# A change to a kernel

A Trainium2 kernel in raw Bass. Each change is traced through the code before it is run; then its result is given, and at the end why.

## The inputs

From the reference program:

~~~python
kernel_name = 'mk_xattn_ffn_d1_seqx_r4_8a6e81'
~~~

The reference program's inputs, by name, type and shape:

~~~text
x: float32 [16, 256, 256]
ctx_768: float32 [16, 77, 192]
L0_xattn_Wq: float32 [256, 512]
L0_xattn_Wk: float32 [192, 512]
L0_xattn_Wv: float32 [192, 512]
L0_xattn_Wo: float32 [512, 256]
L0_xattn_bo: float32 [256]
L0_ffn_wqkv: float32 [2, 256, 1536]
L0_ffn_q_scale: float32 [2, 64]
L0_ffn_k_scale: float32 [2, 64]
L0_ffn_wo: float32 [2, 512, 256]
L0_ffn_ln_g: float32 [2, 256]
L0_ffn_ln_b: float32 [2, 256]
L0_ffn_w1: float32 [2, 256, 1364]
L0_ffn_b1: float32 [2, 1364]
L0_ffn_w2: float32 [2, 682, 256]
L0_ffn_b2: float32 [2, 256]
~~~

## The kernel

This version passes the check below. Parts that the changes do not touch are left out, as marked.

~~~python
from contextlib import ExitStack
import numpy as np
import concourse.bass as bass
from concourse import mybir
F32 = mybir.dt.float32
F32R = mybir.dt.float32r
ALU = mybir.AluOpType
ACT = mybir.ActivationFunctionType
AX = mybir.AxisListType
P = 128
SEQS, T, D = 16, 256, 256
NT = T // P
KC = D // P
HEADS, DH = 8, 64
INNER = HEADS * DH
IC = INNER // P
CTX, CD = 77, 192
LAYERS = 2
ITEMS = LAYERS * SEQS
HID = int(D * 4 * 2 / 3)
FC = -(-HID // P)
TAIL = HID - (FC - 1) * P
TAIL_G = 64
W1C = 2 * (FC - 1) + 1
QKV = 3 * INNER
# ... lines 26 to 33 left out
WEIGHT = {name: n + 1 for n, name in enumerate(
    ["xq", "xo", "wo0", "w20", "qkv0", "w10", "qkv1", "wo1", "w11", "w21"])}
def rope_tables():
# ... lines 37 to 40 left out
    scale = (base[None, :] ** power[:, None]).astype(np.float32)
# ... lines 42 to 54 left out
def at(n, per, k):
    if isinstance(n, int):
        return n * per + k
    i, c = n
    return i * (2 * per) + (c * per + k)
def of_parity(n):
    return 16 * (n // 2 + 1) if isinstance(n, int) else n[0] * 16 + 16 * (n[1] // 2 + 1)
def plus(n, d):
    return n + d if isinstance(n, int) else (n[0], n[1] + d)
# ... lines 64 to 67 left out
def build(nc, x, ctx_in, xwq, xwk, xwv, xwo, xbo, wqkv, qsc, ksc, wo, lng, lnb, w1, b1, w2, b2, rope, mask, ident, out):
    ctx = ExitStack()
    with ctx:
        def sb(name, shape, dt=F32, where=ctx):
            return where.enter_context(nc.sbuf_tensor(name, shape, dt))
        def sem(name):
            return ctx.enter_context(nc.semaphore(name))
        y_dram = nc.dram_tensor("y_state", (SEQS, P, NT, D), F32, kind="Internal").ap()
        x1_dram = nc.dram_tensor("x1_state", (SEQS, P, NT, D), F32, kind="Internal").ap()
        pb = ctx.enter_context(nc.psum_tensor("pb", [P, 8, 512], F32))
# ... lines 78 to 85 left out
        b1_t = sb("b1_t", [P, LAYERS, 2, FC])
        lng_t = sb("lng_t", [P, LAYERS, KC])
        lnb_t = sb("lnb_t", [P, LAYERS, KC])
# ... lines 89 to 92 left out
        w1_hi = sb("w1_hi", [P, KC, W1C, P], F32R)
        w1_lo = sb("w1_lo", [P, KC, W1C, P], F32R)
        w2_hi = sb("w2_hi", [P, FC, D], F32R)
        w2_lo = sb("w2_lo", [P, FC, D], F32R)
        raw_a = sb("raw_a", [P, KC * QKV])
# ... lines 98 to 132 left out
        L = ctx.enter_context(ExitStack())
# ... lines 134 to 153 left out
        h_n = sb("h_n", [P, NT, D], where=L)
        h_hi = sb("h_hi", [P, KC, T], F32R, L)
        h_lo = sb("h_lo", [P, KC, T], F32R, L)
# ... lines 157 to 162 left out
        x_cur = sb("x_cur", [P, NT, D], where=L)
# ... lines 164 to 167 left out
        id_in, const_in = sem("id_in"), sem("const_in")
        raw_a_in, raw_b_in = sem("raw_a_in"), sem("raw_b_in")
        w_hi, w_lo = sem("w_hi"), sem("w_lo")
        const_made = sem("const_made")
        zero_made = sem("zero_made")
        x_load, c_load = [sem(f"x_load{u}") for u in range(2)], [sem(f"c_load{u}") for u in range(2)]
        x_bst, x_bmv = sem("x_bst"), sem("x_bmv")
        x_eps, x_rst = sem("x_eps"), sem("x_rst")
        x_norm = sem("x_norm")
        x_bias = sem("x_bias")
        x_tr, c_tr = sem("x_tr"), sem("c_tr")
        x_thi, x_tlo = sem("x_thi"), sem("x_tlo")
        c_cp = sem("c_cp")
        x_pq, x_pk, x_pv = sem("x_pq"), sem("x_pk"), sem("x_pv")
        x_cq, x_ck, x_cv = sem("x_cq"), sem("x_ck"), sem("x_cv")
        x_s, x_max, x_exp, x_rec, x_pn = sem("x_s"), sem("x_max"), sem("x_exp"), sem("x_rec"), sem("x_pn")
        x_ptr, x_ptc, x_av = sem("x_ptr"), sem("x_ptc"), sem("x_av")
        x_ohi, x_olo, x_wo = sem("x_ohi"), sem("x_olo"), sem("x_wo")
        x_res1, y_bst, y_bmv, y_eps, y_rst, y_norm = [sem(n) for n in (
            "x_res1", "y_bst", "y_bmv", "y_eps", "y_rst", "y_norm")]
        x1_store, y_store = sem("x1_store"), sem("y_store")
        stats_seen, scores_seen = sem("stats_seen"), sem("scores_seen")
        cur_load, res_load, orig_load, x2_store = [sem(n) for n in (
            "cur_load", "res_load", "orig_load", "x2_store")]
        pe_down, dve_down = sem("pe_down"), sem("dve_down")
        pe_xt, act_xhi, dve_xlo = sem("pe_xt"), sem("act_xhi"), sem("dve_xlo")
        pe_qkv, act_sq, act_v = sem("pe_qkv"), sem("act_sq"), sem("act_v")
        dve_ss, dve_cl, dve_rope = sem("dve_ss"), sem("dve_cl"), sem("dve_rope")
        pool_inv, pool_sum, pool_qk = sem("pool_inv"), sem("pool_sum"), sem("pool_qk")
        pe_qkt, act_qkt = sem("pe_qkt"), sem("act_qkt")
        pe_s, dve_max, act_exp, dve_rec, dve_pn = sem("pe_s"), sem("dve_max"), sem("act_exp"), sem("dve_rec"), sem("dve_pn")
# ... lines 199 to 205 stand in the diff
        x_rows = x.rearrange("s (t p) d -> s p t d", p=P)
        out_rows = out.rearrange("s (t p) d -> s p t d", p=P)
        def one(t, n):
            return t[bass.ds(n, 1)].rearrange("o p t d -> p (o t) d")
# ... lines 210 to 217 left out
        def x_roles(g):
            whole = isinstance(g, int)
            a = None if whole and g >= SEQS else g
            b = None if whole and not 1 <= g <= SEQS else plus(g, -1)
            d = None if whole and g < 2 else plus(g, -2)
            return a, b, d, (g if whole else g[1]) % 2
# ... lines 224 to 236 left out
        def l_roles(g):
            a = g if not isinstance(g, int) or g < ITEMS else None
            b = plus(g, -1) if not isinstance(g, int) or 1 <= g <= ITEMS else None
            c = plus(g, -2) if not isinstance(g, int) or 2 <= g <= ITEMS + 1 else None
            d = plus(g, -3) if not isinstance(g, int) or g >= 3 else None
            return a, b, c, d, (g if isinstance(g, int) else g[1]) % 2
        def has_next(a):
            return a is not None and not (isinstance(a, int) and a == ITEMS - 1)
        QKV_PLACE = {(0, 0): 1, (0, 1): 2, (0, 2): 3, (1, 0): 4, (1, 2): 5, (1, 1): 6}
        W1_BANK = [4, 0, 1, 2, 4, 0]
        S_BANK = [3, 4, 3, 4, 3, 4]
        PT_BANK = [5, 7, 5, 7, 5, 2]
        QT_BANK = [5, 4, 1, 2]
        def heads_of(u):
            return range(u // 2 * 4 + u % 2, u // 2 * 4 + 4, 2) if u < 4 else range(u % 2, HEADS, 2)
        def layer_of(n, layer):
            return n // SEQS if isinstance(n, int) else layer
        def seq_of(n, layer):
            return n % SEQS if isinstance(n, int) else n[0] * 2 + (n[1] - layer * SEQS)
# ... lines 256 to 262 stand in the diff
            nonlocal CONSTS
            def load_x(n):
                par = (n if isinstance(n, int) else n[1]) % 2
                sp.dma_start(x_in[:, par], one(x_rows, index(n))).then_inc(x_load[par], 16)
                sp.dma_start(c_in[0:CTX, par, 0:CD],
                             ctx_in[bass.ds(index(n), 1)].rearrange("o s d -> s (o d)")).then_inc(c_load[par], 16)
            sp.wait_ge(zero_made, 1)
            load_x(0)
            sp.dma_start(ones_at[:], ident).then_inc(id_in, 16)
            sp.dma_start(raw_a[:, 0:KC * INNER].rearrange("p (c n) -> p c n", c=KC),
                         xwq.rearrange("(c p) n -> p c n", p=P)).then_inc(raw_a_in, 16)
            sp.dma_start(raw_a[:, KC * INNER:KC * INNER + IC * D].rearrange("p (c n) -> p c n", c=IC),
                         xwo.rearrange("(c p) n -> p c n", p=P)).then_inc(raw_a_in, 16)
# ... lines 276 to 283 left out
            for layer in range(LAYERS):
                consts.append((b2_t[:, layer], b2[layer].partition_broadcast(P)))
                consts.append((b1_t[:, layer], b1[layer]))
                consts.append((lng_t[:, layer], lng[layer]))
                consts.append((lnb_t[:, layer], lnb[layer]))
# ... lines 289 to 293 left out
            for dst, src in consts:
                sp.dma_start(dst, src).then_inc(const_in, 16)
            CONSTS = 16 * len(consts)
# ... lines 297 to 304 left out
            def load_w1(layer):
                sp.dma_start(raw_a[:, 0:KC * W1C * P].rearrange("p (c n) -> p c n", c=KC),
                             w1[layer].rearrange("(c p) n -> p c n", p=P)).then_inc(raw_a_in, 16)
            load_b(0)
            def run_x(g):
                a, b, d, par = x_roles(g)
                if d is not None:
                    sp.wait_ge(x_res1, at(d, 1, 1))
                    sp.dma_start(one(x1_dram, index(d)), x1_x[:]).then_inc(x1_store, 16)
                    sp.wait_ge(y_norm, at(d, 1, 1))
                    sp.dma_start(one(y_dram, index(d)), y_x[:]).then_inc(y_store, 16)
                if not isinstance(g, int) or g < SEQS - 2:
                    sp.wait_ge(x_norm, at(a, 1, 1))
                    sp.wait_ge(x_bias, at(a, 1, 1))
                    sp.wait_ge(c_tr, at(a, 1, 1))
                    load_x(plus(a, 2))
                if isinstance(g, int) and g == 0:
                    sp.wait_ge(w_lo, WEIGHT["xo"])
                    load_qkv(0)
                if isinstance(g, int) and g == 1:
                    sp.wait_ge(w_lo, WEIGHT["qkv0"])
                    load_w1(0)
                    load_b(1)
                if isinstance(g, int) and g == SEQS - 1:
                    sp.wait_ge(y_store, 16 * (SEQS - 2))
                    sp.dma_start(x_cur[:], one(y_dram, 0)).then_inc(cur_load, 16)
                    sp.dma_start(x_res[:], one(y_dram, 0)).then_inc(res_load, 16)
                    sp.wait_ge(w_lo, WEIGHT["w10"])
# ... lines 333 to 335 left out
            with sp.Fori(1, SEQS // 2 - 2) as i:
                for u in range(2):
                    run_x((i, u + 1))
            for g in range(SEQS - 3, SEQS + 2):
                run_x(g)
            sp.wait_ge(x1_store, 16 * SEQS)
# ... lines 342 to 347 stand in the diff
                        sp.dma_start(x_res[:], one(y_dram, seq_of(b, layer))).then_inc(res_load, 16)
                if d is not None:
                    if layer_of(d, layer) == LAYERS - 1:
                        sp.wait_ge(dve_out, at(plus(d, -SEQS), 1, 1))
                        dst = out_rows
                    else:
                        sp.wait_ge(dve_x2, at(d, 1, 1))
                        dst = y_dram
# ... lines 356 to 364 stand in the diff
                    load_w1(1)
            l_iterations(sp, run_l, between)
            sp.wait_ge(x2_store, 16 * ITEMS)
        @block.tensor
        def _(pe):
            def bank(b):
                return pb[:, b]
            def split_product(dst, pairs):
                for n, (s_hi, s_lo, m_hi, m_lo) in enumerate(pairs):
                    for k, (s, m) in enumerate(((s_hi, m_hi), (s_hi, m_lo), (s_lo, m_hi))):
                        mm = pe.matmul(dst, s, m, start=(n == 0 and k == 0),
                                       stop=(n == len(pairs) - 1 and k == 2))
                return mm
            def turn_x(n):
                pe.wait_ge(cur_load, at(n, 16, 16))
                for c in range(KC):
                    for t in range(NT):
# ... lines 382 to 387 stand in the diff
                    for t in range(NT):
                        mm = pe.transpose(pb[:, 0, c * T + t * P:c * T + t * P + P], xn[:, t, c * P:c * P + P], id_f)
                mm.then_inc(x_tr, 1)
                pe.wait_ge(c_load[par], of_parity(a))
                for c in range(2):
                    mm = pe.transpose(pb[:, 1, c * P:c * P + CTX], c_in[0:CTX, par, c * P:c * P + P],
                                      id_f[0:CTX, 0:CTX])
                mm.then_inc(c_tr, 1)
            def x_scores(b, par, t):
# ... lines 397 to 401 left out
                for k in range(4):
                    for odd in range(2):
                        r = odd * DH
                        mm = pe.matmul(pb[:, 2 + odd, k * P:k * P + CTX], xq_t[r:r + DH, par, k, t * P:t * P + P],
                                       xk_t[r:r + DH, par, k, :], start=True, stop=True)
                        if k == 3:
                            mm.then_inc(x_s, 1)
            def x_probs(b, u):
# ... lines 410 to 412 left out
                for k in range(4):
                    mm = pe.transpose(pb[0:CTX, u % 2, k * P:k * P + P], x_p[:, u, k, :], id_f)
                mm.then_inc(x_ptr, 1)
            def x_values(b, par, t):
# ... lines 417 to 419 left out
                for k in range(4):
                    for odd in range(2):
                        h = 2 * k + odd
                        r, col = odd * DH, (k % 2) * T + t * P
                        mm = pe.matmul(pb[r:r + DH, 6 + k // 2, col:col + P], x_v[0:CTX, par, h * DH:h * DH + DH],
                                       x_pt[0:CTX, 2 * t + odd, k, :], start=True, stop=True)
                mm.then_inc(x_av, 1)
            def x_out(a, d):
# ... lines 428 to 433 left out
                for t in range(NT):
                    rows = slice(t * P, t * P + P)
                    mm = split_product(pb[:, 1, t * D:t * D + D],
# ... lines 437 to 439 left out
            def x_queries(a):
                pe.wait_ge(x_thi, at(a, 1, 1))
                pe.wait_ge(x_tlo, at(a, 1, 1))
                for c in range(IC):
                    cols = slice(c * P, c * P + P)
                    mm = split_product(pb[:, 4 + c // 2, (c % 2) * T:(c % 2) * T + T],
# ... lines 446 to 449 left out
            def x_keys_values(a):
# ... lines 451 to 453 left out
                for c in range(IC):
                    for k in range(2):
                        mm = pe.matmul(pb[:, 6, c * P:c * P + CTX], xk_w[:, k, c * P:c * P + P], c_t[:, k, :],
                                       start=(k == 0), stop=(k == 1))
                mm.then_inc(x_pk, 1)
                for k in range(2):
                    mm = pe.matmul(pb[0:CTX, 7, :], c_t[:, k, :], xv_w[:, k, :], start=(k == 0), stop=(k == 1))
                mm.then_inc(x_pv, 1)
            def run_x(g):
                a, b, d, par = x_roles(g)
                was = 1 - par
                if isinstance(g, int) and g == 0:
                    x_turn(0, 0)
                    pe.wait_ge(w_lo, WEIGHT["xq"])
# ... lines 468 to 483 left out
                if b is not None:
# ... lines 485 to 487 left out
                        pe.wait_ge(x_ck, at(a, 1, 1))
                        pe.wait_ge(x_cv, at(a, 1, 1))
                    for t in range(NT):
# ... lines 491 to 496 stand in the diff
                b = QKV_BANK[t, part]
                if (t, part) == (0, 0):
                    pe.wait_ge(act_xhi, at(a, 1, 1))
# ... lines 500 to 502 left out
                elif t == 0:
                    if isinstance(a, int) and a == 0:
                        pe.wait_ge(x_res1, SEQS)
                    else:
                        pe.wait_ge(act_qkt, at(plus(a, -1), 4, 3 if part == 1 else 4))
# ... lines 508 to 511 left out
                cols = slice(part * INNER, part * INNER + INNER)
                mm = split_product(bank(b), [(xt_hi[:, c * T + t * P:c * T + t * P + P],
                                              xt_lo[:, c * T + t * P:c * T + t * P + P],
                                              wqkv_hi[:, c, cols], wqkv_lo[:, c, cols]) for c in range(KC)])
                mm.then_inc(pe_qkv, 1)
            def shift_down(c):
                pe.wait_ge(dve_x1, at(c, 1, 1))
# ... lines 519 to 524 stand in the diff
                    pe.wait_ge(dve_max, at(b, UNITS, 5))
                for k in range(KC):
                    for t in range(NT):
                        mm = pe.transpose(pb[:, 3, k * T + t * P:k * T + t * P + P], h_n[:, t, k * P:k * P + P], id_f)
                mm.then_inc(pe_ht, 1)
            def hidden(a, b, c, m):
# ... lines 531 to 537 stand in the diff
                if m == 1 and a is not None:
                    pe.wait_ge(dve_rope, at(a, NT, NT))
                if m == 3 and b is not None:
                    pe.wait_ge(act_pt, at(b, UNITS, UNITS))
                if m >= 4:
                    pe.wait_ge(dve_hg, at(c, FC, m - 3))
                for part in range(2 if m < FC - 1 else 1):
                    n = 2 * m + part
                    mm = split_product(pb[:, W1_BANK[m], part * T:part * T + T],
                                       [(w1_hi[:, k, n], w1_lo[:, k, n], h_hi[:, k], h_lo[:, k]) for k in range(KC)])
                mm.then_inc(pe_w1, 1)
            def scores(b, j):
# ... lines 550 to 555 left out
                q_cols = slice(P, T) if win1 else slice(0, P)
                heads = 512 // keys
                for k in range(heads):
                    for u in (2 * j, 2 * j + 1):
                        h = heads_of(u)[k]
                        ch, r = h // 2, (h % 2) * DH
                        mm = pe.matmul(pb[:, S_BANK[u], k * keys:k * keys + keys], qk_t[r:r + DH, 0, ch, q_cols],
                                       qk_t[r:r + DH, 1, ch, 0:keys], start=True, stop=True)
                        if k == heads - 1:
                            mm.then_inc(pe_s, 1)
            def turn_p(a, b, d, u):
# ... lines 567 to 573 left out
                for k in range(4):
                    mm = pe.transpose(pb[:, PT_BANK[u], k * P:k * P + P], p_t[:, u % 4, k * P:k * P + P], id_f)
                mm.then_inc(pe_pt, 1)
            def weigh(b, c, par, j):
# ... lines 578 to 582 left out
                for k in range(2 if j < 2 else 4):
                    for t in range(NT if j < 2 else 1):
                        for u in (2 * j, 2 * j + 1):
# ... lines 586 to 588 left out
                            mm = pe.matmul(pb[r:r + DH, 6 + h // 4, col:col + P], v_t[:, par, t, h * DH:h * DH + DH],
                                           pt_t[:, u % 4, piece * P:piece * P + P],
                                           start=(t == 0), stop=(t == NT - 1 or j == 2))
                mm.then_inc(pe_av, 1)
            def feed(c, d, k):
                if k == 0:
                    if isinstance(d, int) and d == SEQS:
                        pe.wait_ge(w_lo, WEIGHT["w21"])
# ... lines 597 to 600 left out
                for t in range(NT):
                    rows = slice(t * P, t * P + P)
                    for j, (s, m) in enumerate(((hg_hi, w2_hi), (hg_hi, w2_lo), (hg_lo, w2_hi))):
                        mm = pe.matmul(pb[:, 7, t * D:t * D + D], s[:, k, rows], m[:, k],
                                       start=(k == 0 and j == 0 and t == 0), stop=(k == FC - 1 and j == 2 and t == NT - 1))
                if k == FC - 1:
                    mm.then_inc(pe_w2, 1)
            def out_product(c, half):
                pe.wait_ge(dve_olo, at(c, 2, half + 1))
                if half == 0 and isinstance(c, int) and c == SEQS:
                    pe.wait_ge(w_lo, WEIGHT["wo1"])
                for t in range(NT):
                    rows = slice(t * P, t * P + P)
                    for k in (2 * half, 2 * half + 1):
                        for j, (s, m) in enumerate(((o_hi, wo_hi), (o_hi, wo_lo), (o_lo, wo_hi))):
                            mm = pe.matmul(pb[:, 6, t * D:t * D + D], s[:, k, rows], m[:, k],
                                           start=(k == 0 and j == 0 and t == 0), stop=(k == IC - 1 and j == 2 and t == NT - 1))
                if half:
# ... lines 619 to 625 stand in the diff
            def turn_qk(a, b, c, k):
                if k == 0:
                    pe.wait_ge(pool_qk, at(a, NT, NT))
                elif k == 1 and c is not None:
# ... lines 630 to 634 left out
                for j in range(2):
                    for t in range(NT):
                        col = (2 * k + j) * P
                        mm = pe.transpose(pb[:, QT_BANK[k], j * T + t * P:j * T + t * P + P],
                                          r_cos[:, t, col:col + P], id_f)
                mm.then_inc(pe_qkt, 1)
# ... lines 641 to 706 left out
            def between(g):
                if g == 0:
                    pe.wait_ge(w_lo, WEIGHT["w10"])
                elif g == SEQS:
                    pe.wait_ge(w_lo, WEIGHT["qkv1"])
            l_iterations(pe, run_l, between)
        @block.scalar
        def _(act):
            def split_hi(name, src, dst):
                nc.scalar.activation(dst, src, ACT.Copy).then_inc(w_hi, 1)
# ... lines 717 to 722 stand in the diff
                if g == 1:
                    act.wait_ge(raw_a_in, 48)
                    cols = slice(m * INNER, m * INNER + INNER)
                    e = nc.scalar.activation(wqkv_hi[:, :, cols], raw_a[:].rearrange("p (c n) -> p c n", c=KC)[:, :, cols],
# ... lines 727 to 735 stand in the diff
                act.wait_ge(x_tr, at(a, 1, 1))
                nc.scalar.activation(xn_hi[:].rearrange("p c t -> p (c t)"), pb[:, 0], ACT.Copy).then_inc(x_thi, 1)
                act.wait_ge(c_tr, at(a, 1, 1))
                nc.scalar.activation(c_t[:], pb[:, 1, 0:2 * P].rearrange("p (c n) -> p c n", c=2)[:, :, 0:CTX],
                                     ACT.Copy).then_inc(c_cp, 1)
            def x_exps(b, u):
                act.wait_ge(x_max, at(b, XUNITS, u + 1))
                if later(b):
                    act.wait_ge(x_ptr, at(plus(b, -1), XUNITS, u + 1))
                for k in range(4):
                    e = nc.scalar.activation(x_p[:, u, k, :], pb[:, 2 + u % 2, k * P:k * P + CTX], ACT.Exp,
                                             bias=x_nm[:, u, k:k + 1], scale=1.0, accum_out=x_sum[:, u, k:k + 1])
                e.then_inc(x_exp, 1)
            def x_probs_copy(b, u):
                act.wait_ge(x_ptr, at(b, XUNITS, u + 1))
                nc.scalar.activation(x_pt[0:CTX, u].rearrange("p k n -> p (k n)"), pb[0:CTX, u % 2],
                                     ACT.Copy).then_inc(x_ptc, 1)
            def run_x(g):
# ... lines 754 to 760 left out
                if a is not None:
                    for k in range(2):
                        act.wait_ge(x_pq, at(a, 2, k + 1))
                        nc.scalar.activation(xq_t[:, par, 2 * k:2 * k + 2].rearrange("p c t -> p (c t)"), pb[:, 4 + k],
                                             ACT.Copy, scale=DH ** -0.5).then_inc(x_cq, 1)
# ... lines 766 to 773 left out
                if a is not None:
                    act.wait_ge(x_pk, at(a, 1, 1))
                    nc.scalar.activation(xk_t[:, par], pb[:, 6].rearrange("p (c n) -> p c n", c=IC)[:, :, 0:CTX],
                                         ACT.Copy).then_inc(x_ck, 1)
                    act.wait_ge(x_pv, at(a, 1, 1))
                    nc.scalar.activation(x_v[0:CTX, par], pb[0:CTX, 7], ACT.Copy).then_inc(x_cv, 1)
                if b is not None:
# ... lines 781 to 783 left out
                    for k in range(2):
                        nc.scalar.activation(xo_hi_t[:, 2 * k:2 * k + 2].rearrange("p c t -> p (c t)"), pb[:, 6 + k],
                                             ACT.Copy).then_inc(x_ohi, 1)
                if a is not None and not (isinstance(a, int) and a == SEQS - 1):
                    x_turned(plus(a, 1))
                if isinstance(g, int) and g == 0:
                    act.wait_ge(raw_b_in, 32)
                    split_hi("wo0", raw_b[:, 0:IC * D].rearrange("p (c n) -> p c n", c=IC), wo_hi[:])
                    split_hi("w20", raw_b[:, IC * D:].rearrange("p (c n) -> p c n", c=FC), w2_hi[:])
            x_iterations(act, run_x)
            def x_hi(n):
                act.wait_ge(pe_xt, at(n, 1, 1))
                dst = shifted(xt_hi)
                nc.scalar.activation(dst, pb[:, 3].rearrange("p (c t) -> p c t", c=KC), ACT.Copy).then_inc(act_xhi, 1)
            def square(a, t, part):
                act.wait_ge(pe_qkv, at(a, 6, QKV_PLACE[t, part]))
                if part == 0 and t == 1:
                    act.wait_ge(dve_ss, at(a, NT, 1))
                elif part == 0 and later(a):
                    act.wait_ge(dve_ss, at(plus(a, -1), NT, NT))
                nc.scalar.activation(qk_sq[:, part * INNER:part * INNER + INNER], pb[:, part], ACT.Square).then_inc(act_sq, 1)
# ... lines 805 to 818 stand in the diff
                w = W1_BANK[m]
                if m < FC - 1:
                    e = nc.scalar.activation(gl[:, m % 3], pb[:, w, T:2 * T], ACT.Gelu, bias=b1_t[:, ly, 1, m:m + 1])
                else:
                    e = nc.scalar.activation(gl[0:TAIL, m % 3], pb[TAIL_G:TAIL_G + TAIL, w, 0:T], ACT.Gelu,
                                             bias=b1_t[TAIL_G:TAIL_G + TAIL, ly, 1, m:m + 1])
                e.then_inc(act_gelu, 1)
            def probs_copy(b, u):
# ... lines 827 to 829 left out
                elif u in (0, 2) and later(b):
                    act.wait_ge(pe_av, at(plus(b, -1), 3, 3 if u == 0 else 2))
                nc.scalar.activation(pt_t[:, u % 4], pb[:, PT_BANK[u]], ACT.Copy).then_inc(act_pt, 1)
            def exps(b, j):
# ... lines 834 to 836 left out
                for k in range(heads):
                    pu = p_t[:, j % 4, k * keys:k * keys + keys]
                    e = nc.scalar.activation(pu, pu, ACT.Exp, bias=s_nm[:, j, k:k + 1], scale=-1.0,
                                             accum_out=s_sum[:, j, k:k + 1])
                e.then_inc(act_exp, 1)
            def out_hi(b):
                act.wait_ge(pe_av, at(b, 3, 3))
                for k in range(2):
                    nc.scalar.activation(o_hi[:, 2 * k:2 * k + 2].rearrange("p c t -> p (c t)"), pb[:, 6 + k],
                                         ACT.Copy).then_inc(act_ohi, 1)
            def copy_qk(a, k):
                act.wait_ge(pe_qkt, at(a, 4, k + 1))
                nc.scalar.activation(qk_t[:, k // 2, 2 * (k % 2):2 * (k % 2) + 2].rearrange("p c t -> p (c t)"),
                                     pb[:, QT_BANK[k]], ACT.Copy).then_inc(act_qkt, 1)
            def next_weights(g, m):
                if not isinstance(g, int):
                    return
                if g == SEQS - 1 and m < 3:
                    act.wait_ge(raw_a_in, 80)
# ... lines 856 to 859 left out
                    if m == 2:
                        e.then_inc(w_hi, 1)
                if g == SEQS + 1 and m == 0:
                    act.wait_ge(raw_b_in, 64)
                    act.wait_ge(pe_wo, SEQS)
                    split_hi("wo1", raw_b[:, 0:IC * D].rearrange("p (c n) -> p c n", c=IC), wo_hi[:])
                if g == SEQS + 2 and m == 0:
                    act.wait_ge(pe_w2, SEQS)
                    split_hi("w21", raw_b[:, IC * D:].rearrange("p (c n) -> p c n", c=FC), w2_hi[:])
            def run_l(g, layer=None):
# ... lines 870 to 880 left out
                    exps(b, 3)
                if a is not None:
                    square(a, 1, 0)
                if b is not None:
# ... lines 885 to 891 stand in the diff
                    probs_copy(b, 1)
                    probs_copy(b, 2)
                    probs_copy(b, 3)
                    exps(b, 5)
# ... lines 896 to 907 left out
                if has_next(a):
                    x_hi(plus(a, 1))
# ... lines 910 to 918 left out
            def between(g):
                if g == 0:
                    x_hi(0)
# ... lines 922 to 934 stand in the diff
                for t in range(NT):
                    e = nc.vector.bn_aggr(mean_var[:, t], stats[:, t])
                e.then_inc(s_out, 1)
            def x_lo(n):
                dve.wait_ge(act_xhi, at(n, 1, 1))
                nc.vector.tensor_tensor(shifted(xt_lo), pb[:, 3].rearrange("p (c t) -> p c t", c=KC),
                                        shifted(xt_hi).bitcast(F32), ALU.subtract).then_inc(dve_xlo, 1)
# ... lines 942 to 947 left out
            def x_normed(a, par):
                dve.wait_ge(x_rst, at(a, 1, 1))
                dve.wait_ge(x_bmv, at(a, 1, 1))
                if later(a):
                    dve.wait_ge(x_tr, at(plus(a, -1), 1, 1))
                for t in range(NT):
                    e = nc.vector.tensor_scalar(xn[:, t], x_in[:, par, t], x_mv[:, 0, t, 0:1], x_rs[:, 0, t:t + 1],
                                                ALU.subtract, ALU.mult)
                e.then_inc(x_norm, 1)
            def x_turned_lo(a):
                dve.wait_ge(x_thi, at(a, 1, 1))
                nc.vector.tensor_tensor(xn_lo[:].rearrange("p c t -> p (c t)"), pb[:, 0],
                                        xn_hi[:].rearrange("p c t -> p (c t)").bitcast(F32),
                                        ALU.subtract).then_inc(x_tlo, 1)
# ... lines 962 to 971 left out
            def run_x(g):
# ... lines 973 to 988 left out
                if d is not None:
                    dve.wait_ge(x_wo, at(d, 1, 1))
                    dve.wait_ge(x_bias, at(d, 1, 1))
                    if later(d):
                        dve.wait_ge(x1_store, at(plus(d, -1), 16, 16))
                    nc.vector.tensor_tensor(x1_x[:].rearrange("p t d -> p (t d)"), pb[:, 1],
                                            x_b[:, par].rearrange("p t d -> p (t d)"), ALU.add).then_inc(x_res1, 1)
# ... lines 996 to 1000 left out
                if ahead:
                    x_stats(plus(a, 1), 1 - par)
# ... lines 1003 to 1005 left out
                if d is not None:
                    dve.wait_ge(y_rst, at(d, 1, 1))
                    dve.wait_ge(y_bmv, at(d, 1, 1))
                    if later(d):
                        dve.wait_ge(y_store, at(plus(d, -1), 16, 16))
                    for t in range(NT):
                        e = nc.vector.tensor_scalar(y_x[:, t], x1_x[:, t], x_mv[:, 1, t, 0:1], x_rs[:, 1, t:t + 1],
                                                    ALU.subtract, ALU.mult)
# ... lines 1014 to 1016 left out
                if ahead:
                    x_normed(plus(a, 1), 1 - par)
                if b is not None:
                    x_norm_probs(b, 3)
# ... lines 1021 to 1028 stand in the diff
                        hi = xo_hi_t[:, 2 * k:2 * k + 2].rearrange("p c t -> p (c t)")
                        nc.vector.tensor_tensor(xo_lo_t[:, 2 * k:2 * k + 2].rearrange("p c t -> p (c t)"), pb[:, 6 + k],
                                                hi.bitcast(F32), ALU.subtract).then_inc(x_olo, 1)
                if ahead:
                    x_turned_lo(plus(a, 1))
                if isinstance(g, int) and g == 0:
                    dve.wait_ge(const_in, CONSTS)
                    for layer in range(LAYERS):
                        for j, tab in enumerate((cos_t, sin_t)):
                            nc.vector.tensor_tensor(
                                tab[:, layer].rearrange("p t j d -> p t (j d)"),
                                rope_raw[:, j].rearrange("p t j d -> p t (j d)"),
                                sc_t[:, layer, j].rearrange("p j d -> p (j d)").unsqueeze(1).broadcast_to([P, NT, 2 * DH]),
                                ALU.mult).then_inc(const_made, 1)
                    split_lo("wo0", raw_b[:, 0:IC * D].rearrange("p (c n) -> p c n", c=IC), wo_hi[:], wo_lo[:])
                    split_lo("w20", raw_b[:, IC * D:].rearrange("p (c n) -> p c n", c=FC), w2_hi[:], w2_lo[:])
            x_iterations(dve, run_x)
            def residual(c):
                dve.wait_ge(pe_wo, at(c, 1, 1))
                dve.wait_ge(res_load, at(c, 16, 16))
                if later(c):
                    dve.wait_ge(pool_x1b, at(plus(c, -1), 1, 1))
                nc.vector.tensor_tensor(x1[:, :, 0:3:2], pb[:, 6].rearrange("p (t c n) -> p t c n", t=NT, c=KC),
# ... lines 1052 to 1057 stand in the diff
                    e = nc.vector.bn_stats(l_st[:, t], x1[:, t, 0:2].rearrange("p c n -> p (c n)"))
                e.then_inc(dve_bst, 1)
                aggregate(l_mv, l_st, dve_bst, dve_bmv, c)
            def norm_h(c):
                dve.wait_ge(pool_rst, at(c, 1, 1))
                dve.wait_ge(dve_bmv, at(c, 1, 1))
                for t in range(NT):
                    e = nc.vector.tensor_scalar(h_n[:, t], x1[:, t, 0:2].rearrange("p c n -> p (c n)"), l_mv[:, t, 0:1],
# ... lines 1066 to 1076 stand in the diff
                                        ALU.add).then_inc(dve_ss, 1)
                dve.wait_ge(dve_ss, at(a, NT, t + 1))
                nc.vector.tensor_scalar(n_cl[:, t], n_sq[:, t], NORM_MIN_SQ, None, ALU.max).then_inc(dve_cl, 1)
            def rotate(a, t, layer):
                dve.wait_ge(act_sq, at(a, 4, 2 * t + 2))
                ly = layer_of(a, layer)
                half = DH // 2
                qk = pb[:, 0:2].rearrange("p j (h d) -> p j h d", d=DH)
                for j in range(2):
                    nc.vector.tensor_tensor(r_cos[:, t, j * INNER:j * INNER + INNER].rearrange("p (h d) -> p h d", d=DH),
                                            qk[:, j], cos_t[:, ly, t, j].unsqueeze(1).broadcast_to([P, HEADS, DH]), ALU.mult)
                for s in range(2):
                    o = r_sin[:, t].rearrange("p (j h d) -> p j h d", j=2, d=DH)[:, :, :, s * half:s * half + half]
                    i = qk[:, :, :, half - s * half:DH - s * half]
                    w = sin_t[:, ly, t, :, s * half:s * half + half].unsqueeze(2).broadcast_to([P, 2, HEADS, half])
                    e = nc.vector.tensor_tensor(o, i, w, ALU.mult)
                e.then_inc(dve_rope, 1)
            def maxes(b, j):
# ... lines 1095 to 1100 left out
                elif later(b):
                    dve.wait_ge(pe_pt, at(plus(b, -1), UNITS, UNITS))
# ... lines 1103 to 1108 left out
            def norm_probs(b, u):
                heads = 2 if u < 4 else 4
                dve.wait_ge(act_exp, at(b, UNITS, u + 1))
                nc.vector.reciprocal(s_inv[:, u, 0:heads], s_sum[:, u, 0:heads]).then_inc(dve_rec, 1)
                dve.wait_ge(dve_rec, at(b, UNITS, u + 1))
                pu = p_t[:, u % 4].rearrange("p (k n) -> p k n", k=heads)
                nc.vector.tensor_tensor(pu, pu, s_inv[:, u, 0:heads].unsqueeze(2).broadcast_to(
                    [P, heads, 512 // heads]), ALU.mult).then_inc(dve_pn, 1)
            def gate(c, m, layer):
                ly = layer_of(c, layer)
                rows = P if m < FC - 1 else TAIL
                dve.wait_ge(act_gelu, at(c, FC, m + 1))
                if m == 0 and later(c):
                    dve.wait_ge(pool_hglo, at(plus(c, -1), FC, FC))
                nc.vector.scalar_tensor_tensor(out=hg[0:rows, m], in0=pb[0:rows, W1_BANK[m], 0:T],
                                               scalar=b1_t[0:rows, ly, 0, m:m + 1], in1=gl[0:rows, m % 3],
                                               op0=ALU.add, op1=ALU.mult).then_inc(dve_hg, 1)
# ... lines 1126 to 1129 left out
            def second_residual(d, par, layer):
                dve.wait_ge(pe_w2, at(d, 1, 1))
                dve.wait_ge(pool_x1b, at(d, 1, 1))
                if not isinstance(d, int) or d >= 2:
                    dve.wait_ge(x2_store, at(plus(d, -2), 16, 16))
                nc.vector.tensor_tensor(x2[:, par].rearrange("p t d -> p (t d)"), pb[:, 7],
                                        x1b[:].rearrange("p t d -> p (t d)"), ALU.add).then_inc(dve_x2, 1)
                if layer_of(d, layer) == LAYERS - 1:
                    dve.wait_ge(dve_x2, at(d, 1, 1))
                    dve.wait_ge(orig_load, at(plus(d, -SEQS), 16, 16))
                    nc.vector.tensor_tensor(x2[:, par], x2[:, par], x_orig[:], ALU.add).then_inc(dve_out, 1)
            def out_lo(b, k):
                dve.wait_ge(act_ohi, at(b, 2, k + 1))
                hi = o_hi[:, 2 * k:2 * k + 2].rearrange("p c t -> p (c t)")
                nc.vector.tensor_tensor(o_lo[:, 2 * k:2 * k + 2].rearrange("p c t -> p (c t)"), pb[:, 6 + k],
                                        hi.bitcast(F32), ALU.subtract).then_inc(dve_olo, 1)
# ... lines 1146 to 1153 stand in the diff
                    maxes(b, 0)
# ... lines 1155 to 1164 stand in the diff
                if c is not None:
                    stats_h(c)
                if b is not None:
                    norm_probs(b, 1)
                    maxes(b, 4)
                    norm_probs(b, 2)
                if c is not None:
                    norm_h(c)
                if b is not None:
                    norm_probs(b, 3)
                if d is not None:
                    second_residual(d, 1 - par, layer)
                if b is not None:
                    norm_probs(b, 4)
                if c is not None:
                    split_h(c)
                if b is not None:
# ... lines 1182 to 1191 stand in the diff
                    gate(c, 2, layer)
                if has_next(a):
                    x_lo(plus(a, 1))
                if c is not None:
# ... lines 1196 to 1207 left out
                if isinstance(g, int) and g == SEQS - 1:
                    split_lo("qkv1", raw_a[:].rearrange("p (c n) -> p c n", c=KC), wqkv_hi[:], wqkv_lo[:])
                if isinstance(g, int) and g == SEQS + 1:
                    split_lo("wo1", raw_b[:, 0:IC * D].rearrange("p (c n) -> p c n", c=IC), wo_hi[:], wo_lo[:])
                if isinstance(g, int) and g == SEQS + 2:
                    split_lo("w21", raw_b[:, IC * D:].rearrange("p (c n) -> p c n", c=FC), w2_hi[:], w2_lo[:])
# ... lines 1214 to 1220 left out
        def _(pool):
# ... lines 1222 to 1265 left out
            def residual_bias(c, d, layer):
                ly = layer_of(c, layer)
# ... lines 1268 to 1302 left out
def kernel(x, ctx_768, L0_xattn_Wq, L0_xattn_Wk, L0_xattn_Wv, L0_xattn_Wo, L0_xattn_bo, L0_ffn_wqkv, L0_ffn_q_scale,
# ... lines 1304 to 1315 left out
    for m in range(FC):
        n = P if m < FC - 1 else TAIL
        for part in range(2):
            src = slice(part * HID + m * P, part * HID + m * P + n)
# ... lines 1320 to 1342 left out
~~~

## The check

Each version is built for the chip and then run in the instruction-level simulator with its race detector on. The run must end, and the outputs must be finite and agree with the reference within bounds. A version can fail by a data race, a semaphore race, a deadlock, NaN or inf, wrong values, a read of memory that it has not written, or a refusal by the build. The simulator fills memory that was never written with NaN and refuses most reads of bytes that still belong to an earlier tile.

## Change 1, to the kernel above

~~~diff
--- before.py
+++ after.py
@@ -199,7 +199,8 @@
         pe_pt, act_pt, pe_av, act_ohi, dve_olo = sem("pe_pt"), sem("act_pt"), sem("pe_av"), sem("act_ohi"), sem("dve_olo")
         pe_wo, dve_x1, pool_x1b = sem("pe_wo"), sem("dve_x1"), sem("pool_x1b")
         dve_bst, dve_bmv, pool_eps, pool_rst, dve_h = [sem(n) for n in ("dve_bst", "dve_bmv", "pool_eps", "pool_rst", "dve_h")]
-        pe_ht, act_h, dve_hhi, dve_hlo = sem("pe_ht"), sem("act_h"), sem("dve_hhi"), sem("dve_hlo")
+        pe_ht, act_hhi, dve_hlo = sem("pe_ht"), sem("act_hhi"), sem("dve_hlo")
+        pe_b1, dve_b1 = sem("pe_b1"), sem("dve_b1")
         pe_w1, act_gelu, dve_hg, dve_hghi, pool_hglo = [sem(n) for n in ("pe_w1", "act_gelu", "dve_hg", "dve_hghi", "pool_hglo")]
         pe_w2, dve_x2, dve_out = sem("pe_w2"), sem("dve_x2"), sem("dve_out")
         CONSTS = 0
@@ -256,7 +257,6 @@
         def shifted(t):
             whole = t[:]
             return bass.AP(tensor=whole.tensor, offset=whole.offset, ap=[list(whole.ap[0]), [T + 1, KC], [1, T]])
-        h_f = h_n[:].rearrange("p t d -> p (t d)").rearrange("p (c t) -> p c t", c=KC)
         block = ctx.enter_context(nc.Block())
         @block.sync
         def _(sp):
@@ -342,6 +342,9 @@
             sp.wait_ge(y_store, 16 * SEQS)
             def run_l(g, layer=None):
                 a, b, c, d, par = l_roles(g)
+                if has_next(a):
+                    sp.wait_ge(pe_xt, at(a, 1, 1))
+                    sp.dma_start(x_cur[:], one(y_dram, seq_of(plus(a, 1), layer))).then_inc(cur_load, 16)
                 if c is not None:
                     sp.wait_ge(dve_x1, at(c, 1, 1))
                     if b is not None:
@@ -356,9 +359,6 @@
                     sp.dma_start(one(dst, seq_of(d, layer)), x2[:, 1 - par]).then_inc(x2_store, 16)
                     if c is not None and layer_of(c, layer) == LAYERS - 1:
                         sp.dma_start(x_orig[:], one(x1_dram, seq_of(c, layer))).then_inc(orig_load, 16)
-                if has_next(a):
-                    sp.wait_ge(pe_xt, at(a, 1, 1))
-                    sp.dma_start(x_cur[:], one(y_dram, seq_of(plus(a, 1), layer))).then_inc(cur_load, 16)
             def between(g):
                 if g == SEQS:
                     sp.wait_ge(w_lo, WEIGHT["qkv1"])
@@ -382,6 +382,14 @@
                         mm = pe.transpose(pb[:, 3, c * T + t * P:c * T + t * P + P], x_cur[:, t, c * P:c * P + P], id_f)
                 mm.then_inc(pe_xt, 1)
             pe.wait_ge(id_in, 16)
+            def shift_of_hidden(layer, dst):
+                pe.wait_ge(raw_a_in, 64 if layer == 0 else 96)
+                w1_raw = raw_a[:, 0:KC * W1C * P].rearrange("p (c m n) -> p c m n", c=KC, n=P)
+                for n in range(W1C):
+                    for k in range(KC):
+                        mm = pe.matmul(dst[:, n:n + 1], w1_raw[:, k, n], lnb_t[:, layer, k:k + 1],
+                                       start=(k == 0), stop=(k == KC - 1))
+                mm.then_inc(pe_b1, 1)
             def x_turn(a, par):
                 pe.wait_ge(x_norm, at(a, 1, 1))
                 for c in range(KC):
@@ -491,6 +499,9 @@
                         x_values(b, was, t)
                 if a is not None and not (isinstance(a, int) and a == SEQS - 1):
                     x_turn(plus(a, 1), 1 - par)
+                if isinstance(g, int) and g == 2:
+                    shift_of_hidden(0, pb[:, 2, 500:500 + W1C])
+                    pe.wait_ge(dve_b1, 2)
             x_iterations(pe, run_x)
             QKV_BANK = {(0, 0): 0, (0, 1): 1, (0, 2): 2, (1, 0): 0, (1, 1): 1, (1, 2): 2}
             def project(a, d, t, part):
@@ -519,6 +530,8 @@
                 pe.matmul(pb[:, 6, 0:P], down_f, x1[:, 0, 2], start=True, stop=True)
                 pe.matmul(pb[:, 6, P:2 * P], down_f, x1[:, 1, 2], start=True, stop=False)
                 pe.matmul(pb[:, 6, P:2 * P], carry_f, x1[:, 0, 2], start=False, stop=True).then_inc(pe_down, 1)
+                if isinstance(c, int) and c == SEQS:
+                    shift_of_hidden(1, pb[:, 6, T:T + W1C])
             def turn_h(b, c):
                 pe.wait_ge(dve_h, at(c, 1, 1))
                 if b is not None:
@@ -531,7 +544,7 @@
                 if m == 0:
                     if isinstance(c, int) and c == SEQS:
                         pe.wait_ge(w_lo, WEIGHT["w11"])
-                    pe.wait_ge(dve_hhi, at(c, 1, 1))
+                    pe.wait_ge(act_hhi, at(c, 1, 1))
                     pe.wait_ge(dve_hlo, at(c, 1, 1))
                     if b is not None:
                         pe.wait_ge(dve_max, at(b, UNITS, UNITS))
@@ -619,7 +632,8 @@
                     mm.then_inc(pe_wo, 1)
             def turn_next(a, b, c):
                 if c is not None:
-                    pe.wait_ge(act_h, at(c, KC, KC))
+                    pe.wait_ge(act_hhi, at(c, 1, 1))
+                    pe.wait_ge(dve_hlo, at(c, 1, 1))
                 elif b is not None:
                     pe.wait_ge(dve_max, at(b, UNITS, 5))
                 turn_x(plus(a, 1))
@@ -717,6 +731,12 @@
             act.wait_ge(raw_a_in, 32)
             split_hi("xq", raw_a[:, 0:KC * INNER].rearrange("p (c n) -> p c n", c=KC), xq_hi[:])
             split_hi("xo", raw_a[:, KC * INNER:KC * INNER + IC * D].rearrange("p (c n) -> p c n", c=IC), xo_hi[:])
+            def split_gained(layer, chunks):
+                w1_raw = raw_a[:, 0:KC * W1C * P].rearrange("p (c m n) -> p c m n", c=KC, n=P)
+                for k in range(KC):
+                    e = nc.scalar.activation(w1_hi[:, k, chunks], w1_raw[:, k, chunks], ACT.Copy,
+                                             scale=lng_t[:, layer, k:k + 1])
+                return e
             def split_third(g, m):
                 if not isinstance(g, int) or not 1 <= g <= 2:
                     return
@@ -727,9 +747,9 @@
                                              ACT.Copy)
                 else:
                     act.wait_ge(raw_a_in, 64)
-                    chunks = slice(m * 4, min(m * 4 + 4, W1C))
-                    e = nc.scalar.activation(w1_hi[:, :, chunks], raw_a[:, 0:KC * W1C * P].rearrange(
-                        "p (c m n) -> p c m n", c=KC, n=P)[:, :, chunks], ACT.Copy)
+                    if m == 0:
+                        act.wait_ge(const_in, CONSTS)
+                    e = split_gained(0, slice(m * 4, min(m * 4 + 4, W1C)))
                 if m == 2:
                     e.then_inc(w_hi, 1)
             def x_turned(a):
@@ -805,14 +825,13 @@
             def copy_v(a, t, par):
                 act.wait_ge(pe_qkv, at(a, 6, QKV_PLACE[t, 2]))
                 nc.scalar.activation(v_t[:, par, t], pb[:, 2], ACT.Copy).then_inc(act_v, 1)
-            def scale_h(c, layer):
+            def h_hi_part(c):
                 act.wait_ge(pe_ht, at(c, 1, 1))
-                ly = layer_of(c, layer)
-                for k in range(KC):
-                    nc.scalar.activation(h_f[:, k], pb[:, 3, k * T:k * T + T], ACT.Identity,
-                                         bias=lnb_t[:, ly, k:k + 1], scale=lng_t[:, ly, k:k + 1]).then_inc(act_h, 1)
+                nc.scalar.activation(h_hi[:].rearrange("p c t -> p (c t)"), pb[:, 3], ACT.Copy).then_inc(act_hhi, 1)
             def gelu(c, m, layer):
                 ly = layer_of(c, layer)
+                if isinstance(c, int) and c % SEQS == 0 and m == 0:
+                    act.wait_ge(dve_b1, 2 * ly + 2)
                 act.wait_ge(pe_w1, at(c, FC, m + 1))
                 if m >= 3 or later(c):
                     act.wait_ge(dve_hg, at(c, FC, m - 2))
@@ -885,7 +904,7 @@
                     probs_copy(b, 0)
                     exps(b, 4)
                 if c is not None:
-                    scale_h(c, layer)
+                    h_hi_part(c)
                 if a is not None:
                     square(a, 1, 1)
                 if b is not None:
@@ -922,13 +941,27 @@
                 elif g == SEQS + 2:
                     act.wait_ge(raw_a_in, 96)
                     act.wait_ge(pe_w1, FC * SEQS)
-                    split_hi("w11", raw_a[:, 0:KC * W1C * P].rearrange("p (c m n) -> p c m n", c=KC, n=P), w1_hi[:])
+                    split_gained(1, slice(0, W1C)).then_inc(w_hi, 1)
             l_iterations(act, run_l, between)
         @block.vector
         def _(dve):
             def split_lo(name, src, hi, lo):
                 dve.wait_ge(w_hi, WEIGHT[name])
                 nc.vector.tensor_tensor(lo, src, hi.bitcast(F32), ALU.subtract).then_inc(w_lo, 1)
+            def split_gained(layer, name):
+                dve.wait_ge(w_hi, WEIGHT[name])
+                w1_raw = raw_a[:, 0:KC * W1C * P].rearrange("p (c m n) -> p c m n", c=KC, n=P)
+                for k in range(KC):
+                    e = nc.vector.scalar_tensor_tensor(out=w1_lo[:, k], in0=w1_raw[:, k], scalar=lng_t[:, layer, k:k + 1],
+                                                       in1=w1_hi[:, k].bitcast(F32), op0=ALU.mult, op1=ALU.subtract)
+                e.then_inc(w_lo, 1)
+            def add_shift(layer, src):
+                dve.wait_ge(pe_b1, layer + 1)
+                whole = b1_t[:, layer, :, 0:FC - 1]
+                nc.vector.tensor_tensor(whole, src[:, 0:W1C - 1].rearrange("p (m j) -> p j m", j=2), whole,
+                                        ALU.add).then_inc(dve_b1, 1)
+                last = b1_t[:, layer, :, FC - 1]
+                nc.vector.tensor_tensor(last, src[:, W1C - 1:W1C].broadcast_to([P, 2]), last, ALU.add).then_inc(dve_b1, 1)
             def aggregate(mean_var, stats, s_stats, s_out, n):
                 dve.wait_ge(s_stats, at(n, 1, 1))
                 dve.sem_inc(stats_seen, 1)
@@ -1021,8 +1054,8 @@
                 if isinstance(g, int) and g == 1:
                     split_lo("qkv0", raw_a[:].rearrange("p (c n) -> p c n", c=KC), wqkv_hi[:], wqkv_lo[:])
                 if isinstance(g, int) and g == 2:
-                    split_lo("w10", raw_a[:, 0:KC * W1C * P].rearrange("p (c m n) -> p c (m n)", c=KC, n=P),
-                             w1_hi[:].rearrange("p c m n -> p c (m n)"), w1_lo[:].rearrange("p c m n -> p c (m n)"))
+                    add_shift(0, pb[:, 2, 500:500 + W1C])
+                    split_gained(0, "w10")
                 if b is not None:
                     for k in range(2):
                         dve.wait_ge(x_ohi, at(b, 2, k + 1))
@@ -1052,6 +1085,8 @@
                                         x_res[:].rearrange("p t (c n) -> p t c n", c=KC), ALU.add).then_inc(dve_x1, 1)
             def stats_h(c):
                 dve.wait_ge(pe_down, at(c, 1, 1))
+                if isinstance(c, int) and c == SEQS:
+                    add_shift(1, pb[:, 6, T:T + W1C])
                 nc.vector.tensor_copy(x1[:, :, 1], pb[:, 6, 0:2 * P].rearrange("p (t n) -> p t n", t=NT)).then_inc(dve_down, 1)
                 dve.wait_ge(dve_down, at(c, 1, 1))
                 for t in range(NT):
@@ -1066,11 +1101,9 @@
                                                 l_rs[:, t:t + 1], ALU.subtract, ALU.mult)
                 e.then_inc(dve_h, 1)
             def split_h(c):
-                dve.wait_ge(act_h, at(c, KC, KC))
-                flat = lambda t: t.rearrange("p c t -> p (c t)")
-                nc.vector.tensor_copy(flat(h_hi[:]), flat(h_f)).then_inc(dve_hhi, 1)
-                dve.wait_ge(dve_hhi, at(c, 1, 1))
-                nc.vector.tensor_tensor(flat(h_lo[:]), flat(h_f), flat(h_hi[:]).bitcast(F32), ALU.subtract).then_inc(dve_hlo, 1)
+                dve.wait_ge(act_hhi, at(c, 1, 1))
+                nc.vector.tensor_tensor(h_lo[:].rearrange("p c t -> p (c t)"), pb[:, 3],
+                                        h_hi[:].rearrange("p c t -> p (c t)").bitcast(F32), ALU.subtract).then_inc(dve_hlo, 1)
             def squares(a, t):
                 dve.wait_ge(act_sq, at(a, 4, 2 * t + 2))
                 nc.vector.tensor_reduce(n_sq[:, t], qk_sq[:].rearrange("p (h d) -> p h d", d=DH), AX.X,
@@ -1146,8 +1179,7 @@
             def run_l(g, layer=None):
                 a, b, c, d, par = l_roles(g)
                 if isinstance(g, int) and g == SEQS + 2:
-                    split_lo("w11", raw_a[:, 0:KC * W1C * P].rearrange("p (c m n) -> p c (m n)", c=KC, n=P),
-                             w1_hi[:].rearrange("p c m n -> p c (m n)"), w1_lo[:].rearrange("p c m n -> p c (m n)"))
+                    split_gained(1, "w11")
                 if a is not None:
                     squares(a, 0)
                 if b is not None:
@@ -1155,10 +1187,10 @@
                     maxes(b, 1)
                 if a is not None:
                     rotate(a, 0, layer)
+                if b is not None:
+                    norm_probs(b, 0)
                 if c is not None:
                     residual(c)
-                if b is not None:
-                    norm_probs(b, 0)
                 if b is not None:
                     maxes(b, 2)
                     maxes(b, 3)
@@ -1182,10 +1214,10 @@
                     maxes(b, 5)
                 if a is not None:
                     rotate(a, 1, layer)
+                if b is not None:
+                    norm_probs(b, 5)
                 if a is not None:
                     squares(a, 1)
-                if b is not None:
-                    norm_probs(b, 5)
                 if c is not None:
                     gate(c, 0, layer)
                     gate(c, 1, layer)
~~~

### Trace

1. The hunks, in order.
- Semaphores: `act_h`, `dve_hhi` go; `act_hhi`, `pe_b1`, `dve_b1` come. `h_f` goes.
- SP `run_l`: the `x_cur` load (`pe_xt`, `cur_load`, `y_dram`) moves to the top; its old copy is removed.
- PE: new `shift_of_hidden` (`raw_a`, `lnb_t`, `pe_b1`); called at g == 2 into bank 2, columns 500.., then a wait on `dve_b1` 2; called at c == 16 into bank 6, columns 256...
- PE `hidden`, `turn_next`: the waits are now on `act_hhi`, `dve_hlo`; the one on `dve_hlo` in `turn_next` is added.
- ACT: `split_gained` (`w1_hi`, `lng_t`, `const_in`); `h_hi_part` (bank 3 to `h_hi`); `gelu` waits on `dve_b1`; w11 split.
- DVE: `split_gained` (`w1_lo`), `add_shift` (`b1_t`, banks 2 and 6), `split_h` reads bank 3.
- DVE `run_l`: `norm_probs(b, 0)` moves before `residual`, `norm_probs(b, 5)` before `squares(a, 1)`.

2. Constants. HID = 682, FC = 6, TAIL = 42, W1C = 11, SEQS = 16, ITEMS = 32. Bank 2 columns 500..510 lie above the last score block, 384..460. Bank 6 columns 256..266 lie above the 0..255 of `shift_down`. Both fit in 512.

3. Moved `x_cur` load. At trip g the SP loads item g+1. For g = 0..14 that is `y_dram[1..15]`, covered by `sp.wait_ge(y_store, 16 * SEQS)`. At g = 15 it is `seq_of(16)` = 0, which must hold the layer-0 result of item 0. Item d = g-3 is stored at trip g, so item 0 went out at g = 3. In general item n+16 is loaded at g = n+15 and item n stored at g = n+3. Is that store complete? `second_residual(d)` waits `x2_store` at `at(d-2, 16, 16)`, and at trip d+3 the SP waits for d on `dve_x2`, or in the last layer on `dve_out`, which `second_residual(d)` raises later still. By the top of trip n+15 the SP has passed that wait for d = n+11, which implies the stores up to n+9. The overwrite of `x_cur` is held by `pe_xt` at a+1. Cycle? `turn_next` of trip g-1 raises it and needs `cur_load` issued at the top of SP trip g-1. No cycle forms.

4. Operands of `shift_of_hidden`. Stationary `w1_raw[:, k, n]` is [128, 128] F32 SBUF, moving `lnb_t[:, layer, k:k+1]` is [128, 1] F32, output one fp32 PSUM column. Groups run one after another: column n finishes both k before the next `start`. The Trainium skill, "PSUM — Partial Sum Buffer", states that a first matmul clears bits over the bank and leaves data alone, so finished columns and finished scores keep their values. In bank 6 the `shift_down` groups are complete in program order before it.

5. Inputs of layer 0's shift. `raw_a_in` counts xq, xo = 32, qkv0 = 48, w10 = 64, qkv1 = 80, w11 = 96, matching the waits. Who orders `lnb_t` for the PE? No printed PE line waits `const_in`. DVE waits `const_in` at g == 0, before `split_lo("wo0")`. At g = 2 the PE's `x_turn(3)` waits `x_norm` 4, raised in DVE trip 2, after that wait. Closed through `x_norm`.

6. Bank 2 at g == 2 (a = 2, b = 1, d = 0). Does the PE write collide with readers of the scores? `x_exps(b, u)` reads bank 2 + u%2, so u = 0 and 2. The PE has issued `x_values(1, t=1)`, whose waits are left out; its operand `x_pt` descends from `x_exp` through `x_pn`, `x_ptr`, `x_ptc`. `x_turn(3)` also precedes. DVE's `add_shift(0)` sits after `x_norm_probs(b, 3)`, which needs the last exps, and waits `pe_b1` 1, so ACT is out of bank 2. The PE then holds on `dve_b1` 2 before trip 3's scores. Cycle? DVE before `add_shift` needs only PE work of trip 2 issued earlier; `x_normed(3)` comes before it.

7. `raw_a` overwrite after layer 0's read. The qkv1 load follows `sp.wait_ge(w_lo, WEIGHT["w10"])`. DVE raises that in `split_gained(0, "w10")`, after `add_shift(0)` has waited `pe_b1` 1. The PE read of `raw_a` is therefore finished. For layer 1 no later load into `raw_a` is printed.

8. Bank 6 at c == 16 (g = 18). `shift_down` runs `pe.wait_ge(dve_x1, 17)`, so `residual` has left bank 6. Three matmuls follow, the last with `.then_inc(pe_down, 1)`, then 22 matmuls into columns 256..266 of the same bank, ending in `pe_b1` = 2. Does the DVE copy of columns 0..255 overlap those writes? `stats_h` waits `pe_down` 17, then `add_shift(1)` begins with `dve.wait_ge(pe_b1, layer + 1)` = 2, and `tensor_copy` stands after it. All bank 6 writes are complete first. The next PE writer of bank 6 is `weigh`; its waits are left out. The new reads stand before the copy in the DVE queue, which that page calls strict FIFO, and before `dve_down`. `raw_a_in` 96 comes from SP `between(16)`, which needs only `w_lo` qkv1 from DVE trip 15.

9. `add_shift` indices. `src[:, 0:10]` as "p (m j) -> p j m" gives [128, 2, 5], element n = 2m + j, the same as `n = 2 * m + part` in `hidden`. Column 10 is the tail chunk: value rows 0..41, gate rows 64..105, broadcast onto both parts; `gate` reads part 0 rows 0..41, `gelu` part 1 rows 64..105. The two instructions write disjoint slices of `b1_t`, each with one PSUM input. `b1_t` was loaded under `const_in`. The identity is (h·g + b)W = h(gW) + bW, with g per partition in both `split_gained`; `w1_lo` = raw·g − hi.

10. Readers of `b1_t`. `gelu` waits `dve_b1` 2 at c = 0 and 4 at c = 16, provided these items run as whole integers; the passing tests `c == SEQS` in `hidden` rest on that too. `gate` waits `act_gelu`, which follows that wait. Layer-0 items still in flight read `b1_t[:, 0]` only.

11. `h_hi`, `h_lo`, bank 3. ACT writes `h_hi` after `pe_ht` c+1; `turn_h(c)` follows `hidden(c-1)` on the PE and matmuls complete in order, so the old readers are done. DVE's read of `h_hi` in `split_h(c-1)` precedes `norm_h(c)`, and `turn_next` waited `dve_hlo`. `split_h` waits `act_hhi`, so ACT and DVE never share bank 3. DVE is a new bank 3 reader: `turn_next` waits `dve_hlo`, and `hidden(m = 0)` waits both counts, before next trip's scores. One increment per item fits `at(c, 1, 1)`. `h_n` loses its ACT writer; `norm_h(c+1)` follows `split_h(c)`, which implies `pe_ht`.

12. Weight splits. `w_hi` still rises once for w10 (m == 2) and once for w11. ACT waits `const_in` for `lng_t`. `w1_lo` at g = 18 is held by `w_hi`, after `pe_w1` 96. An F32R output from `scalar_tensor_tensor` appears already if `hg` is such; its type is left out, and the Trainium skill does not say.

13. Reorders. `norm_probs(b, 0)` needs `act_exp` after `maxes(b, 0)`; `norm_probs(b, 5)` needs `exps(b, 5)` after `maxes(b, 5)`, which ACT issues without `squares(a, 1)`. Both stand earlier. `rotate(a, 1)` already waits `act_sq` 4. No cycle shows in the printed lines.

14. Weighing. No fault follows from the printed lines. The riskiest new access is the bank 6 write at c = 16, issued after `pe_down` fires; `dve.wait_ge(pe_b1, layer + 1)` closes it. Remaining doubt lies in the left-out waits of `weigh` and `x_values` and in build limits on one-column matmuls. The version should pass.

Verdict before the run: it passes the check (chance of passing: 66 in 100).

### Result

The version passed the check. It also gave the right result on a Trainium2 chip.

## Why change 1 passed

A near version failed with a data race:

~~~text
PsumBankConflict: PSUM bank conflict (core 0): DVE READ(pb) and the earlier PE WRITE(pb) both use PSUM bank 2, partitions 0-31, and nothing orders them: the earlier instruction is PE instruction #275 and engine DVE is only synchronized with PE instructions through #268.
Prior Instruction I-774 :  PE Matmult out=[dt.float32@pb_set+1408:[[4096, 128], [1, 77]]] in=[dt.float32@xk_t_set+231:[[616, 64], [1, 77]], dt.float32@xq_t_set+768:[[2048, 64], [1, 128]]] start_tensor_calc=True stop_tensor_calc=True tile_size=(64, 128) tile_position=(0, 0)  update:S[x_s]++1
[cut]
~~~

From that version to this one:

~~~diff
--- before.py
+++ after.py
@@ -502,4 +502,5 @@
                 if isinstance(g, int) and g == 2:
                     shift_of_hidden(0, pb[:, 2, 500:500 + W1C])
+                    pe.wait_ge(dve_b1, 2)
             x_iterations(pe, run_x)
             QKV_BANK = {(0, 0): 0, (0, 1): 1, (0, 2): 2, (1, 0): 0, (1, 1): 1, (1, 2): 2}
~~~

The tightest spot was bank 2 at g == 2. The change parks the layer-0 shift in `pb[:, 2, 500:500 + W1C]`, columns 500..510, while `x_scores` writes bank `2 + odd` for every item `b`. `dve.wait_ge(pe_b1, layer + 1)` orders the read in `add_shift` after the shift matmuls, not before later PE writes. The scores that follow on the PE are held by `pe.wait_ge(dve_b1, 2)`, met when both `tensor_tensor` reads have finished.

The near version lacks that line. Its message names a bank 2 matmul at offset 1408 = 2·512 + 384, 77 columns, on `xq_t` and `xk_t`, raising `x_s`: the k == 3, odd == 0 matmul of `x_scores`, columns 384..460. DVE was synchronized only through PE #268, and #275 is seven later, the seventh matmul of that call. So #268 is likely the last shift matmul. The one line that differs waits on `dve_b1`, whose first two increments come only from `add_shift(0, ...)`, and the earlier kernel passed without that read, so the unnamed DVE read is in `add_shift(0, ...)`.

The columns are disjoint. The rule comes from the Trainium skill, "PSUM — Partial Sum Buffer", and the message agrees: two engines in one bank and quadrant collide whatever the address. `x_scores` stands in the earlier kernel, which had no such read. In bank 6, `pe_b1` at 2 precedes the `tensor_copy`; dropping that order was not run. The chip run gave the right result, which shows one schedule only.

The trace in hindsight. The forecast was right. Step 6 decided it: "The PE then holds on `dve_b1` 2 before trip 3's scores" names the line whose absence produced the conflict. Step 14 ranked bank 6 as riskier; the near run failed in bank 2. One sentence of step 11 is false as written: "DVE is a new bank 3 reader". The printed `x_lo` already reads `pb[:, 3]` on DVE; only the read in `split_h` is new. The ordering that step gives for it is not affected. Step 6 rested on left-out waits of `x_values` and `x_norm_probs`, step 8 on those of `weigh`, step 10 on unprinted `l_iterations`, step 13 on left-out ACT order. Step 12 left the type of `hg` open. The result settles that the build accepts one-column F32 matmuls and the F32R output of `scalar_tensor_tensor`, and that the detector found no race at the left-out waits.

To carry over. When a change borrows spare columns of a PSUM bank that is in use, check every side: the new write is ordered after the other engines' earlier accesses to the bank, the new read after the new write and after the other engines' earlier accesses, and the next access by another engine, here the bank's next PE writer, after the new read, even at disjoint columns.
